# A change to a kernel

A Trainium2 kernel in raw Bass. Each change is traced through the code before it is run; then its result is given, and at the end why.

## The inputs

From the reference program:

~~~python
kernel_name = 'mk_lm_tower_d1_tok_ids512_r4_5c5a82'
~~~

The reference program's inputs, by name, type and shape:

~~~text
x: int32 [16, 512]
L0_tok_W: float32 [128, 50257]
L0_attn_W1: float32 [128, 10]
L0_attn_W2: float32 [10, 128]
L0_ffn_router_w1: float32 [128, 128]
L0_ffn_router_b1: float32 [128]
L0_ffn_router_w2: float32 [8, 128]
L0_ffn_router_b2: float32 [8]
L0_ffn_norm_s_w: float32 [128]
L0_ffn_norm_s_b: float32 [128]
L0_ffn_norm_t_w: float32 [128]
L0_ffn_norm_t_b: float32 [128]
L0_ffn_sp_in_w: float32 [4, 384, 128]
L0_ffn_sp_in_b: float32 [4, 384]
L0_ffn_sp_out_w: float32 [4, 128, 128]
L0_ffn_sp_out_b: float32 [4, 128]
L0_ffn_tq_w: float32 [4, 128, 128]
L0_ffn_tq_b: float32 [4, 128]
L0_ffn_tk_w: float32 [4, 128, 128]
L0_ffn_tk_b: float32 [4, 128]
L0_ffn_tv_w: float32 [4, 128, 128]
L0_ffn_tv_b: float32 [4, 128]
L0_ffn_tp_w: float32 [4, 128, 128]
L0_ffn_tp_b: float32 [4, 128]
L0_ffn_cross_in_w: float32 [384, 128]
L0_ffn_cross_in_b: float32 [384]
L0_ffn_cross_out_w: float32 [128, 128]
L0_ffn_cross_out_b: float32 [128]
L0_ffn_norm_mlp_w: float32 [128]
L0_ffn_norm_mlp_b: float32 [128]
L0_ffn_mlp_w1: float32 [512, 128]
L0_ffn_mlp_b1: float32 [512]
L0_ffn_mlp_w2: float32 [128, 512]
L0_ffn_mlp_b2: float32 [128]
~~~

## The kernel

This version passes the check below. Parts that the changes do not touch are left out, as marked.

~~~python
from contextlib import ExitStack
import concourse.bass as bass
from concourse import mybir
ALU = mybir.AluOpType
ACT = mybir.ActivationFunctionType
AX_X = mybir.AxisListType.X
F32 = mybir.dt.float32
BF16 = mybir.dt.bfloat16
I32 = mybir.dt.int32
U32 = mybir.dt.uint32
P = 128
B, T = 16, 512
NB = T // P
H, HD = 8, 16
K = 4
F = 4 * P
NPART = 3
Q_PARTS = (0, 0, 0, 1, 1, 2)
K_PARTS = (0, 1, 2, 0, 1, 0)
NPROD = len(Q_PARTS)
# ... lines 21 to 24 left out
SCALE = HD ** -0.5
# ... lines 26 to 29 left out
TILES = H * NB
# ... lines 31 to 40 left out
def exists(b):
    return not isinstance(b, int) or 0 <= b < B
# ... lines 43 to 64 left out
def ring_place(kind, b, n, ring):
    steady = {"S": -1, "T": 0, "C": 4}
    u = unit_no(kind, b) if isinstance(b, int) else steady[kind] % 3
    assert 3 * TILES % ring == 0
    return (TILES * u + n) % ring
def at_least(eng, sem, value):
    if not isinstance(value, int) or value > 0:
        eng.wait_ge(sem, value)
def program(nc, x_ids, table, w12, router_w1, router_b1, router_w2, router_b2, norms, s_in, s_out, t_in, t_out,
            c_in, c_out, c_bias, mlp_w1, mlp_b1, mlp_w2, mlp_b2, out):
    out_v = out.rearrange("b (n p) d -> b p n d", p=P)
    with ExitStack() as ctx:
        ident = ctx.enter_context(nc.sbuf_tensor("ident", [P, P], F32))
        low = ctx.enter_context(nc.sbuf_tensor("low", [P, 1], F32))
        high = ctx.enter_context(nc.sbuf_tensor("high", [P, 1], F32))
        eps_t = ctx.enter_context(nc.sbuf_tensor("eps_t", [P, NB], F32))
        minus_half = ctx.enter_context(nc.sbuf_tensor("minus_half", [P, NB], F32))
        norm_cols = ctx.enter_context(nc.sbuf_tensor("norm_cols", [P, 6], F32))
        expert = ctx.enter_context(nc.sbuf_tensor("expert", [1, 2 * B], I32))
        X = ctx.enter_context(nc.sbuf_tensor("X", [P, B * NB, P + 2], F32))
        xhatT = ctx.enter_context(nc.sbuf_tensor("xhatT", [P, B, T], F32))
        psum = ctx.enter_context(nc.psum_tensor("psum", [P, 8, 512], F32))
        scrap = ctx.enter_context(nc.sbuf_tensor("scrap", [1, 1], F32))
        shared = (scrap, ident, low, high, eps_t, minus_half, norm_cols, expert, X, xhatT, psum)
# ... lines 89 to 94 stand in the diff
    return tile[:, bass.ds(NB * b + n, 1), 0:P].rearrange("p o d -> p (o d)")
def embed_and_mix(nc, shared, x_ids, table, w12, router_w1, router_b1, router_w2, router_b2, norms, out_v):
    scrap, ident, low, high, eps_t, minus_half, norm_cols, expert, X, xhatT, psum = shared
    with ExitStack() as ctx:
        def sb(name, shape, dt=F32):
            return ctx.enter_context(nc.sbuf_tensor(name, shape, dt))
        def sem(name):
            return ctx.enter_context(nc.semaphore(name))
# ... lines 103 to 112 left out
        mv = sb("mv", [P, NB, 2])
        std = sb("std", [P, NB])
        rstd = sb("rstd", [P, NB])
        mv2 = sb("mv2", [P, 2, NB, 2])
# ... lines 117 to 122 stand in the diff
        xh = sb("xh", [P, NB, P])
        xT = sb("xT", [P, T])
        parts = sb("parts", [64, NPART, B, T], BF16)
        qsd = sb("qsd", [P, B, T], BF16)
        ksd = sb("ksd", [P, B, T], BF16)
        mx = sb("mx", [P, B * NB])
        ng = sb("ng", [B * NB // 2, 2, P])
        ng_r = sb("ng_r", [B * NB // 2, 2, P])
        ng_p = sb("ng_p", [B * NB // 2, 2, NPART, P], BF16)
# ... lines 132 to 145 left out
        got = [sem("got0"), sem("got1")]
# ... lines 147 to 153 left out
        stacked = sem("stacked")
        scored = sem("scored")
        reduced = sem("reduced")
        max_turned = sem("max_turned")
        neg_step = sem("neg_step")
        rows_in = [sem("rows_in0"), sem("rows_in1")]
# ... lines 160 to 163 left out
        h2_ready = sem("h2_ready")
        h2_saved = sem("h2_saved")
        six2, stats2, var2, rstd2 = sem("six2"), sem("stats2"), sem("var2"), sem("rstd2")
# ... lines 167 to 172 stand in the diff
        pooled_in = sem("pooled_in")
        r_pe, r_act, r_dve = sem("r_pe"), sem("r_act"), sem("r_dve")
# ... lines 175 to 191 stand in the diff
                sp.dma_start(ids[:], x_ids).then_inc(loaded, 16)
                sp.dma_start(w12_t[:], w12).then_inc(loaded, 16)
                sp.dma_start(rw1[:], router_w1).then_inc(loaded, 16)
# ... lines 195 to 198 left out
                def stack(pair):
                    at_least(sp, stacked, 16 * 2 * NPROD * pair)
                    sp.wait_ge(lr_lo, 2 * pair + 2)
                    both = bass.ds(2 * pair, 2)
                    for g in range(NPROD):
                        sp.dma_start(qsd[HD * g:HD * g + HD, both, :], parts[0:HD, Q_PARTS[g], both, :])\
                            .then_inc(stacked, 16)
                        sp.dma_start(ksd[HD * g:HD * g + HD, both, :], parts[32:32 + HD, K_PARTS[g], both, :])\
                            .then_inc(stacked, 16)
                stack(0)
                with sp.Fori(1, B // 2) as pair:
                    stack(pair)
                for half in range(2):
                    sp.wait_ge(neg_step, 5 * half + 5)
                    for k in range(NPART):
                        sp.dma_start(qsd[RA + k:RA + k + 1, B // 2 * half:B // 2 * half + B // 2, :]
                                     .rearrange("o b (n t) -> o (b n) t", t=P), ng_p[:, half, k, :])\
                            .then_inc(rows_in[half], 16)
                with sp.Fori(0, B) as b:
                    sp.wait_ge(h2_ready, b + 1)
                    sp.dma_start(out_v[bass.ds(b, 1), :, :, :].rearrange("b p n d -> p (b n) d"),
                                 h[:, bass.ds(NB * b, NB), :]).then_inc(h2_saved, 16)
# ... lines 221 to 225 left out
            def _(pool):
                nc.gpsimd.memset(ident[:], 0.0)
                nc.gpsimd.memset(mean_col[:], 1.0 / T)
                nc.gpsimd.memset(eps_t[:], EPS)
                nc.gpsimd.memset(minus_half[:], -0.5)
                nc.gpsimd.iota(place[:], pattern=[[1, K]], base=-K, channel_multiplier=0,
                               allow_small_or_imprecise_dtypes=True).then_inc(consts, 1)
                pool.wait_ge(consts, 1)
                nc.gpsimd.affine_select(out=ident[:], in_=ident[:], compare_op=ALU.not_equal, fill=1.0, base=0,
                                        pattern=[[-1, P]], channel_multiplier=1).then_inc(consts, 1)
                pool.wait_ge(loaded, 16 * LOADS)
                def fetch(b):
                    if b >= 2:
                        pool.wait_ge(got[b % 2], 64 * (b // 2))
                    for n in range(NB):
                        nc.gpsimd.indirect_dma_start(
                            h[:, NB * b + n, :], None, table,
                            bass.IndirectOffsetOnAxis(ap=ids[:, NB * b + n:NB * b + n + 1].bitcast(U32), axis=0),
                        ).then_inc(got[b % 2], 16)
                def low_part(b):
                    pool.wait_ge(lr_mid, b + 1)
                    nc.gpsimd.tensor_tensor(parts[:, 2, b, :], rem[:, b, :], parts[:, 1, b, :], ALU.subtract)\
                        .then_inc(lr_lo, 1)
                for b in range(B + LO_LAG):
                    if exists(b):
# ... lines 251 to 267 stand in the diff
                def statistics(source, b, six_ready, stats, mv):
                    for n in range(NB):
                        last = nc.vector.bn_stats(six[:, n, :], source(n))
                    last.then_inc(six_ready, 1)
                    dve.wait_ge(six_ready, b + 1)
                    settle(nc, scrap)
                    for n in range(NB):
                        last = nc.vector.bn_aggr(mv[:, n, :], six[:, n, :])
                    last.then_inc(stats, 1)
                def normalise(to, source, mv, rstd, done):
                    for n in range(NB):
                        last = nc.vector.tensor_scalar(to(n), source(n), mv[:, n, 0:1], rstd[:, n:n + 1],
                                                       ALU.subtract, ALU.mult)
                    last.then_inc(done, 1)
                nc.vector.memset(X[:, :, P:P + 1], 1.0)
                nc.vector.memset(ksd[RA:RA + 32, :, :], 1.0)
                dve.wait_ge(consts, 2)
                nc.vector.tensor_reduce(high[:], ident[:].rearrange("p (j r) -> p j r", r=32)[:, :, HD:32],
# ... lines 286 to 294 stand in the diff
                        dve.wait_ge(scored, b - MAX_LAG + 1)
                        nc.vector.tensor_reduce(mx[:, bass.ds(NB * (b - MAX_LAG), NB)], psum[:, 0:4, :], AX_X, ALU.max)\
                            .then_inc(reduced, 1)
                    if exists(b):
                        dve.wait_ge(std1, b + 1)
                        nc.vector.reciprocal(rstd[:], std[:]).then_inc(rstd1, 1)
                        dve.wait_ge(stats1, b + 1)
                        dve.wait_ge(rstd1, b + 1)
                        at_least(dve, turned1, b - 1)
                        at_least(dve, x_kept, b - 1)
                        normalise(lambda n: xs[:, odd, n, :], lambda n: tokens(h, b, n), mv, rstd, normed1)
                    if exists(b - 1):
                        dve.wait_ge(lr_hi, b)
                        nc.vector.tensor_tensor(rem[:, bass.ds(b - 1, 1), :].rearrange("p o t -> p (o t)"),
                                                psum[0:64, LR, :],
# ... lines 310 to 330 stand in the diff
                        dve.wait_ge(summed, b + 1)
                        sums = psum[:, 4:6, :].rearrange("p a (c e) -> p a c e", c=2)
                        nc.vector.reciprocal(rsum[:].rearrange("p (a c) -> p a c", a=2), sums[:, :, :, P])\
                            .then_inc(recip, 1)
                        dve.wait_ge(recip, b + 1)
                        for n in range(NB):
                            last = nc.vector.scalar_tensor_tensor(
                                out=tokens(h, b, n), in0=sums[:, n // 2, n % 2, 0:P], scalar=rsum[:, n:n + 1],
                                in1=tokens(h, b, n), op0=ALU.mult, op1=ALU.add)
                        last.then_inc(h2_ready, 1)
                        dve.wait_ge(h2_ready, b + 1)
                        settle(nc, scrap)
# ... lines 343 to 351 stand in the diff
                        normalise(lambda n: xs[:, 1 - odd, n, :], lambda n: tokens(h, b - 1, n),
                                  mv2[:, 1 - odd, :, :], rstd2_t[:, 1 - odd, :], x_ready)
                        dve.wait_ge(x_ready, b)
                        settle(nc, scrap)
                        statistics(lambda n: xs[:, 1 - odd, n, :], b - 1, six3, stats3, mv3)
                halves_of_pairs(dve, second_norms, 2, B // 2, B // 2 + 1)
                dve.wait_ge(pooled_in, B)
                nc.vector.tensor_copy(pooled[:], psum[:, POOLED, 0:B]).then_inc(r_dve, 1)
                dve.wait_ge(r_pe, 2)
                nc.vector.tensor_tensor(rl[:], psum[0:B, 1, 0:2 * K], rb2[:], ALU.add).then_inc(r_dve, 1)
# ... lines 362 to 364 left out
                nc.vector.tensor_scalar(rsc[:, 1:2], rsc[:, 0:1], -1.0, None, ALU.mult).then_inc(r_dve, 1)
# ... lines 366 to 368 left out
                nc.vector.tensor_scalar(rl[:], rex[:], rsc[:, 3:4], None, ALU.mult).then_inc(r_dve, 1)
# ... lines 370 to 373 left out
                for a in range(2):
                    last = nc.vector.scalar_tensor_tensor(out=rpen[:, K * a:K * a + K], in0=rl[:, K * a:K * a + K],
                                                          scalar=rsc[:, 4 + a:5 + a], in1=place[:],
                                                          op0=ALU.is_ge, op1=ALU.mult)
# ... lines 378 to 382 left out
                nc.vector.tensor_scalar(rid_i[:], rid[:], float(K), float(K - 1), ALU.add, ALU.min).then_inc(r_dve, 1)
            @block.scalar
            def _(act):
                def factors(b, odd):
                    if exists(b):
                        act.wait_ge(stats1, b + 1)
                        at_least(act, rstd1, b)
                        nc.scalar.activation(std[:], mv[:, :, 1], ACT.Sqrt, bias=eps_t[:, 0:1]).then_inc(std1, 1)
                    if exists(b - 1):
                        act.wait_ge(lr_ready, b)
                        nc.scalar.activation(parts[:, 0, bass.ds(b - 1, 1), :].rearrange("p o t -> p (o t)"),
                                             psum[0:64, LR, :], ACT.Copy).then_inc(lr_hi, 1)
                    if exists(b - 2):
                        act.wait_ge(lr_rem, b - 1)
                        nc.scalar.activation(parts[:, 1, bass.ds(b - 2, 1), :], rem[:, bass.ds(b - 2, 1), :], ACT.Copy)\
                            .then_inc(lr_mid, 1)
                    if exists(b):
                        act.wait_ge(turned1, b + 1)
                        at_least(act, lr_ready, b)
                        nc.scalar.activation(xT[:], psum[:, TURN, :], ACT.Copy).then_inc(xT_ready, 1)
                        act.wait_ge(normed1, b + 1)
                        nc.scalar.activation(X[:, bass.ds(NB * b, NB), 0:P], xs[:, odd, :, :], ACT.Copy)\
                            .then_inc(x_kept, 1)
                halves_of_pairs(act, factors, 1, B // 2, B // 2 + 1)
                def soften(b, odd):
                    act.wait_ge(logits_in, b + 1)
                    at_least(act, summed, b - 1)
                    nc.scalar.activation(probs[:, odd, :, :], psum[:, 0:4, :], ACT.Exp, scale=SCALE_D).then_inc(exped, 1)
                def keep(b, odd):
                    act.wait_ge(x_ready, b + 1)
                    act.wait_ge(summed, b + 1)
                    nc.scalar.activation(X[:, bass.ds(NB * b, NB), 0:P], xs[:, odd, :, :], ACT.Copy).then_inc(x_stored, 1)
# ... lines 415 to 425 stand in the diff
                nc.scalar.activation(rh[:], psum[:, 0, 0:B], ACT.Gelu, bias=rb1[:]).then_inc(r_act, 1)
                act.wait_ge(r_dve, 4)
                nc.scalar.activation(rex[:], rl[:], ACT.Exp, bias=rsc[:, 1:2], accum_out=rsc[:, 2:3]).then_inc(r_act, 1)
            @block.tensor
# ... lines 430 to 436 stand in the diff
                        for n in range(NB):
                            last = nc.tensor.transpose(psum[:, TURN, P * n:P * n + P], xs[:, odd, n, :], ident[:])
# ... lines 439 to 446 stand in the diff
                                psum[:, n, :], qsd[0:RA, bass.ds(c, 1), P * n:P * n + P].rearrange("p o t -> p (o t)"),
                                ksd[0:RA, bass.ds(c, 1), :].rearrange("p o t -> p (o t)"), start=True, stop=True)
                        last.then_inc(scored, 1)
                    if exists(b):
                        pe.wait_ge(xT_ready, b + 1)
# ... lines 452 to 463 stand in the diff
                        last = nc.tensor.matmul(
                            psum[:, n, :], ksd[0:RB, bass.ds(b, 1), P * n:P * n + P].rearrange("p o t -> p (o t)"),
                            qsd[0:RB, bass.ds(b, 1), :].rearrange("p o t -> p (o t)"), start=True, stop=True)
                    last.then_inc(logits_in, 1)
                def mix(b, odd):
                    pe.wait_ge(exped, b + 1)
                    at_least(pe, h2_ready, b)
                    for n in range(NB):
                        for s in range(NB):
                            last = nc.tensor.matmul(
                                psum[:, 4 + n // 2, 256 * (n % 2):256 * (n % 2) + P + 1],
                                probs[:, odd, s, P * n:P * n + P],
                                X[:, bass.ds(NB * b + s, 1), 0:P + 1].rearrange("p o d -> p (o d)"),
                                start=(s == 0), stop=(s == NB - 1))
                    last.then_inc(summed, 1)
                def turn(b, odd):
                    pe.wait_ge(x_ready, b + 1)
                    for n in range(NB):
                        last = nc.tensor.matmul(psum[:, POOLED, bass.ds(b, 1)], xs[:, odd, n, :], mean_col[:],
                                                start=(n == 0), stop=(n == NB - 1))
                    last.then_inc(pooled_in, 1)
                    pe.wait_ge(xh_ready, b + 1)
                    at_least(pe, xhatT_kept, b)
                    for n in range(NB):
# ... lines 488 to 505 stand in the diff
                pe.wait_ge(r_act, 1)
                nc.tensor.matmul(psum[0:B, 1, 0:2 * K], rh[:], rw2[:], start=True, stop=True).then_inc(r_pe, 1)
def attend(nc, shared, s_in, s_out, t_in, t_out, c_in, c_out, c_bias):
    scrap, ident, low, high, eps_t, minus_half, norm_cols, expert, X, xhatT, psum = shared
    with ExitStack() as ctx:
        def sb(name, shape, dt=F32):
            return ctx.enter_context(nc.sbuf_tensor(name, shape, dt))
        def sem(name):
            return ctx.enter_context(nc.semaphore(name))
        KINDS = "STC"
# ... lines 516 to 524 left out
        mx = {k: sb(f"mx_{k}", [P, TILES]) for k in KINDS}
# ... lines 526 to 534 left out
        ng = sb("ng2", [TILES, P])
        ng_r = sb("ng2_r", [TILES, P])
        ng_p = sb("ng2_p", [TILES, NPART, P], BF16)
# ... lines 538 to 559 left out
        rows_in = {k: sem(f"rows_in_{k}") for k in KINDS}
        scored = sem("scored2")
        reduced = sem("reduced2")
        neg_step = sem("neg_step2")
# ... lines 564 to 599 left out
            return P * (tile // 4 % NB) if kind == "T" else 0
# ... lines 601 to 612 left out
        with nc.Block() as block:
            @block.sync
            def _(sp):
                for tile, source in ((w_in["C"], c_in), (w_out["C"], c_out), (ob, c_bias)):
                    sp.dma_start(tile[:], source).then_inc(w_fixed, 16)
                def weights(kind, b, tile, packs, done, use):
# ... lines 619 to 623 left out
                    sp.dma_start(tile[:], packs[bass.ds(e, 1), :, :].rearrange("o p n -> p (o n)")).then_inc(done, 16)
# ... lines 625 to 634 left out
                def slot_program(i, slot):
                    (kn, bn), _, (kb, bb), _ = units(i, slot)
                    if exists(bb):
                        sp.wait_ge(neg_step, 5 * (unit_no(kb, bb) + 1))
                        for k in range(NPART):
                            sp.dma_start(qs[kb][RA + k:RA + k + 1, :, :].rearrange("o h (n t) -> o (h n) t", t=P),
                                         ng_p[:, k, :]).then_inc(rows_in[kb], 16)
# ... lines 642 to 653 left out
            def _(pool):
# ... lines 655 to 664 left out
                def affine(to, b, norm, name):
                    number = input_no(name, b)
                    at_least(pool, affine_done, number)
                    w, s = (norm_cols[:, c:c + 1].broadcast_to([P, T]) for c in (2 * norm, 2 * norm + 1))
                    nc.gpsimd.tensor_tensor(scaled[:], xhatT[:, bass.ds(b, 1), :].rearrange("p o t -> p (o t)"), w,
                                            ALU.mult).then_inc(scaled_in, 1)
                    pool.wait_ge(scaled_in, number + 1)
                    nc.gpsimd.tensor_tensor(to[:], scaled[:], s, ALU.add).then_inc(affine_done, 1)
# ... lines 673 to 684 left out
                def slot_program(i, slot):
# ... lines 686 to 695 left out
                    if exists(bo):
# ... lines 697 to 700 left out
                        nc.gpsimd.tensor_tensor(oT[:], u_all[:], s_recip[:], ALU.mult).then_inc(o_ready, 1)
# ... lines 702 to 713 left out
            def _(dve):
                for k in KINDS:
                    nc.vector.memset(ks[k][RA:P, :, :], 1.0)
                nc.vector.tensor_copy(ident_bf[:], ident[:]).then_inc(consts, 1)
                dve.wait_ge(ones_in, 1)
                def reduce(kind, b, n):
# ... lines 720 to 722 left out
                    nc.vector.tensor_reduce(mx[kind][:, n:n + 1], psum[:, ring_place(kind, b, n, RL), 0:last_key], AX_X, ALU.max)\
                        .then_inc(reduced, 1)
                def negate(kind, b):
                    u = unit_no(kind, b)
                    dve.wait_ge(desk_full, desk_use("m" + kind, b) + 1)
                    nc.vector.tensor_scalar(ng[:], desk[0:TILES, 0:P], -1.0, None, ALU.mult).then_inc(desk_free, 1)
                    dve.wait_ge(desk_free, desk_use("m" + kind, b) + 1)
                    if before(kind, b):
                        pk, pb = before(kind, b)
                        dve.wait_ge(rows_in[pk], 16 * NPART * (pb + 1))
                    nc.vector.tensor_copy(ng_p[:, 0, :], ng[:]).then_inc(neg_step, 1)
                    dve.wait_ge(neg_step, 5 * u + 1)
                    nc.vector.tensor_tensor(ng_r[:], ng[:], ng_p[:, 0, :], ALU.subtract).then_inc(neg_step, 1)
                    dve.wait_ge(neg_step, 5 * u + 2)
                    nc.vector.tensor_copy(ng_p[:, 1, :], ng_r[:]).then_inc(neg_step, 1)
                    dve.wait_ge(neg_step, 5 * u + 3)
                    nc.vector.tensor_tensor(ng_p[:, 2, :], ng_r[:], ng_p[:, 1, :], ALU.subtract).then_inc(neg_step, 2)
# ... lines 740 to 755 left out
                def merge(kind, b):
# ... lines 757 to 762 left out
                    nc.vector.scalar_tensor_tensor(out=s_all[:], in0=sums, scalar=low[:], in1=s_low[:],
                                                   op0=ALU.mult, op1=ALU.add).then_inc(high_out, 1)
# ... lines 765 to 786 left out
                                nc.vector.scalar_tensor_tensor(out=t_outT[:], in0=desk, scalar=w_out["T"][:, O_B:O_B + 1],
                                                               in1=xres[:], op0=ALU.add, op1=ALU.add)\
# ... lines 789 to 798 left out
            def _(act):
                def project(kind, b, c):
# ... lines 801 to 808 left out
                    if before(kind, b):
                        pk, pb = before(kind, b)
                        act.wait_ge(stack_in[pk], 16 * 2 * NPROD * (pb + 1))
# ... lines 812 to 817 left out
                def exponential(kind, b, n):
# ... lines 819 to 823 left out
                    nc.scalar.activation(probs[:, n // 4 % 2, n % 4, t0:T], psum[:, LOGITS + ring_place(kind, b, n, RC), t0:T], ACT.Exp,
                                         scale=SCALE).then_inc(exped, 1)
                def reciprocal(kind, b):
# ... lines 827 to 831 left out
                    nc.scalar.activation(s_recip[:], s_log[:], ACT.Exp, scale=-1.0).then_inc(recip, 1)
                def slot_program(i, slot):
                    (kn, bn), _, (kb, bb), (ko, bo) = units(i, slot)
                    for n in range(TILES):
# ... lines 836 to 845 left out
                        if n == 28 and exists(bb):
# ... lines 847 to 850 left out
                            nc.scalar.activation(s_low[:], sums, ACT.Copy, scale=high[:]).then_inc(low_out, 1)
# ... lines 852 to 870 left out
            def _(pe):
# ... lines 872 to 894 left out
                def score(kind, b, n):
                    u = unit_no(kind, b)
                    if n == 0:
                        pe.wait_ge(stack_in[kind], 16 * 2 * NPROD * (b + 1))
# ... lines 899 to 907 left out
                def logits(kind, b, n):
                    u = unit_no(kind, b)
                    if n == 0:
                        pe.wait_ge(rows_in[kind], 16 * NPART * (b + 1))
# ... lines 912 to 949 left out
                def slot_program(i, slot):
                    (kn, bn), (ka, ba), (kb, bb), (ko, bo) = units(i, slot)
                    for n in range(TILES):
                        if exists(ba):
                            score(ka, ba, n)
                        if n == 1 and exists(bb):
                            pe.wait_ge(reduced, TILES * (unit_no(kb, bb) + 1))
                            at_least(pe, desk_free, desk_use("m" + kb, bb))
                            nc.tensor.transpose(desk[0:TILES, 0:P], mx[kb][:], ident[:]).then_inc(desk_full, 1)
# ... lines 959 to 975 left out
def feed_forward(nc, shared, mlp_w1, mlp_b1, mlp_w2, mlp_b2, out_v):
    scrap, ident, low, high, eps_t, minus_half, norm_cols, expert, X, xhatT, psum = shared
    with ExitStack() as ctx:
        def sb(name, shape, dt=F32):
            return ctx.enter_context(nc.sbuf_tensor(name, shape, dt))
        def sem(name):
            return ctx.enter_context(nc.semaphore(name))
        w1 = sb("w1", [P, F])
        b1 = sb("b1", [P, F // P])
        w2 = sb("w2", [P, F // P, P])
        b2 = sb("b2", [P, P])
        six = sb("six3", [P, NB, 6])
        mv = sb("mv3", [P, NB, 2])
        vare = sb("vare3", [P, NB])
# ... lines 990 to 996 stand in the diff
        loaded = sem("loaded3")
        h2_in = [sem("h2_in0"), sem("h2_in1")]
        six_r, stats, var, root = sem("six_r"), sem("stats_r"), sem("var_r"), sem("root_r")
        normed, turned, hT_ready = sem("normed_r"), sem("turned_r"), sem("hT_ready")
        up_done, gelu_done, down_done = sem("up_done"), sem("gelu_done"), sem("down_done")
        base_a, base_b = sem("base_a"), sem("base_b")
        y_ready = sem("y_ready")
        stored = [sem("stored0"), sem("stored1")]
        TURN, DOWN = 0, 5
        with nc.Block() as block:
            @block.sync
            def _(sp):
                for tile, source in ((w1, mlp_w1), (b1, mlp_b1), (w2, mlp_w2), (b2, mlp_b2)):
                    sp.dma_start(tile[:], source).then_inc(loaded, 16)
                def fetch(b, odd):
                    sp.dma_start(h2[:, odd, :, :], out_v[bass.ds(b, 1), :, :, :].rearrange("b p n d -> p (b n) d"))\
                        .then_inc(h2_in[odd], 16)
                fetch(0, 0)
                fetch(1, 1)
                def store(b, odd):
                    sp.wait_ge(y_ready, b + 1)
                    sp.dma_start(out_v[bass.ds(b, 1), :, :, :].rearrange("b p n d -> p (b n) d"), y[:, odd, :, :])\
                        .then_inc(stored[odd], 16)
                with sp.Fori(0, B // 2 - 1) as pair:
                    for odd in range(2):
                        b = 2 * pair + odd
                        sp.wait_ge(base_a, b + 1)
                        fetch(b + 2, odd)
                        store(b, odd)
                for odd in range(2):
                    store(B - 2 + odd, odd)
                sp.wait_ge(stored[0], 8 * B)
                sp.wait_ge(stored[1], 8 * B)
# ... lines 1030 to 1055 stand in the diff
                    dve.wait_ge(six_r, b + 1)
                    settle(nc, scrap)
# ... lines 1058 to 1063 stand in the diff
                    for n in range(NB):
# ... lines 1065 to 1106 stand in the diff
                def turn(b):
                    pe.wait_ge(normed, b + 1)
                    at_least(pe, hT_ready, b)
                    for n in range(NB):
                        last = nc.tensor.transpose(psum[:, TURN, P * n:P * n + P], xs[:, n, :], ident[:])
# ... lines 1112 to 1139 stand in the diff
    from concourse.bass_utils import run_bass_kernel_spmd
    a = {k.removeprefix("L0_").removeprefix("ffn_"): np.asarray(v) for k, v in inputs.items()}
    rows = np.arange(P).reshape(GQ, 4, HD).transpose(1, 0, 2).reshape(P)
# ... lines 1143 to 1145 left out
    def spread(row):
        return np.broadcast_to(row, (P, P))
# ... lines 1148 to 1154 left out
    given = {
# ... lines 1156 to 1161 left out
        "router_b2": np.broadcast_to(a["router_b2"], (B, 2 * K)),
# ... lines 1163 to 1185 left out
~~~

## The check

Each version is built for the chip and then run in the instruction-level simulator with its race detector on. The run must end, and the outputs must be finite and agree with the reference within bounds. A version can fail by a data race, a semaphore race, a deadlock, NaN or inf, wrong values, a read of memory that it has not written, or a refusal by the build. The simulator fills memory that was never written with NaN and refuses most reads of bytes that still belong to an earlier tile. The race detector takes semaphore waits and drains, with what follows from them, as order. Queue order serves between TensorE's matmuls and transposes, except in the row-tile case below; on another engine it does not order a compute instruction's write after an earlier compute instruction's read, whatever the distance. It also counts as data races, when nothing orders them, two engines on one PSUM bank and 32-partition quadrant, reads included; two matmuls from different row tiles of one tiling mode into one bank and quadrant; and two Pool instructions in which different Q7 cores both read or both write the same 16 partitions, the cores being counted from each operand's start partition. A wait on an engine's compute instruction covers its earlier compute instructions. Most reads of SBUF or PSUM bytes last written under another tensor's name are refused, padding included.

## Change 1, to the kernel above

~~~diff
--- before.py
+++ after.py
@@ -89,6 +89,18 @@
         embed_and_mix(nc, shared, x_ids, table, w12, router_w1, router_b1, router_w2, router_b2, norms, out_v)
         attend(nc, shared, s_in, s_out, t_in, t_out, c_in, c_out, c_bias)
         feed_forward(nc, shared, mlp_w1, mlp_b1, mlp_w2, mlp_b2, out_v)
+def halves_of_pairs(eng, body, peeled, steady, last):
+    for pair in range(peeled):
+        body(2 * pair, 0)
+        body(2 * pair + 1, 1)
+    with eng.Fori(peeled, steady) as pair:
+        body(2 * pair, 0)
+        body(2 * pair + 1, 1)
+    for pair in range(steady, last):
+        body(2 * pair, 0)
+        body(2 * pair + 1, 1)
+def pair_of(b, odd):
+    return b // 2 if isinstance(b, int) else (b - odd) // 2
 def settle(nc, scrap):
     nc.vector.memset(scrap[:], 0.0)
 def tokens(tile, b, n):
@@ -117,6 +129,7 @@
         rstd2_t = sb("rstd2_t", [P, 2, NB])
         mv3 = sb("mv3_t", [P, NB, 2])
         rstd3_t = sb("rstd3_1", [P, NB])
+        shift3 = sb("shift3", [P, NB])
         vare2 = sb("vare2", [P, NB])
         vare3 = sb("vare3_t", [P, NB])
         xs = sb("xs", [P, 2, NB, P])
@@ -167,6 +180,7 @@
         x_ready = sem("x_ready")
         x_stored = sem("x_stored")
         six3, stats3, var3, rstd3 = sem("six3"), sem("stats3"), sem("var3"), sem("rstd3")
+        shift_ready = sem("shift_ready")
         xh_ready = sem("xh_ready")
         turned2 = sem("turned2")
         xhatT_kept = sem("xhatT_kept")
@@ -175,17 +189,8 @@
         expert_in = sem("expert_in")
         MAXIMA, LR, TURN, POOLED = 4, 5, 6, 7
         LOADS = 7
+        HALF_AT = B
         LO_LAG, SCORE_LAG, MAX_LAG = 4, 6, 7
-        def halves_of_pairs(eng, body, peeled, steady, last):
-            for pair in range(peeled):
-                body(2 * pair, 0)
-                body(2 * pair + 1, 1)
-            with eng.Fori(peeled, steady) as pair:
-                body(2 * pair, 0)
-                body(2 * pair + 1, 1)
-            for pair in range(steady, last):
-                body(2 * pair, 0)
-                body(2 * pair + 1, 1)
         with nc.Block() as block:
             @block.sync
             def _(sp):
@@ -251,17 +256,19 @@
                         fetch(b)
                     if exists(b - LO_LAG):
                         low_part(b - LO_LAG)
-                def root(stats, var, done, number, mv, vare, rstd):
+                def root(stats, var, done, number, mv, vare, rstd, used=None):
                     pool.wait_ge(stats, number + 1)
                     at_least(pool, done, number)
                     nc.gpsimd.tensor_tensor(vare[:], mv[:, :, 1], eps_t[:], ALU.add).then_inc(var, 1)
                     pool.wait_ge(var, number + 1)
+                    if used:
+                        at_least(pool, used, number)
                     nc.gpsimd.tensor_tensor(rstd, vare[:], minus_half[:], ALU.pow).then_inc(done, 1)
                 def roots(b, odd):
                     if exists(b):
                         root(stats2, var2, rstd2, b, mv2[:, odd, :, :], vare2, rstd2_t[:, odd, :])
                     if exists(b - 1):
-                        root(stats3, var3, rstd3, b - 1, mv3[:], vare3, rstd3_t[:])
+                        root(stats3, var3, rstd3, b - 1, mv3[:], vare3, rstd3_t[:], xh_ready)
                 halves_of_pairs(pool, roots, 1, B // 2, B // 2 + 1)
             @block.vector
             def _(dve):
@@ -286,9 +293,25 @@
                                         mybir.AxisListType.XY, ALU.add).then_inc(halves, 1)
                 dve.wait_ge(halves, 1)
                 nc.vector.tensor_scalar(low[:], high[:], -1.0, 1.0, ALU.mult, ALU.add)
+                def negate(half):
+                    dve.wait_ge(max_turned, half + 1)
+                    nc.vector.tensor_scalar(ng[:, half, :], psum[0:B * NB // 2, MAXIMA, 0:P], -1.0, None, ALU.mult)\
+                        .then_inc(neg_step, 1)
+                    dve.wait_ge(neg_step, 5 * half + 1)
+                    nc.vector.tensor_copy(ng_p[:, half, 0, :], ng[:, half, :]).then_inc(neg_step, 1)
+                    dve.wait_ge(neg_step, 5 * half + 2)
+                    nc.vector.tensor_tensor(ng_r[:, half, :], ng[:, half, :], ng_p[:, half, 0, :], ALU.subtract)\
+                        .then_inc(neg_step, 1)
+                    dve.wait_ge(neg_step, 5 * half + 3)
+                    nc.vector.tensor_copy(ng_p[:, half, 1, :], ng_r[:, half, :]).then_inc(neg_step, 1)
+                    dve.wait_ge(neg_step, 5 * half + 4)
+                    nc.vector.tensor_tensor(ng_p[:, half, 2, :], ng_r[:, half, :], ng_p[:, half, 1, :], ALU.subtract)\
+                        .then_inc(neg_step, 1)
                 def first_norm(b, odd):
-                    if exists(b):
-                        dve.wait_ge(got[odd], 64 * (b // 2 if isinstance(b, int) else (b - odd) // 2) + 64)
+                    if isinstance(b, int) and b == HALF_AT + 1:
+                        negate(0)
+                    if exists(b):
+                        dve.wait_ge(got[odd], 64 * pair_of(b, odd) + 64)
                         settle(nc, scrap)
                         statistics(lambda n: tokens(h, b, n), b, six1, stats1, mv)
                     if exists(b - MAX_LAG):
@@ -310,21 +333,6 @@
                                                 parts[:, 0, bass.ds(b - 1, 1), :].rearrange("p o t -> p (o t)"),
                                                 ALU.subtract).then_inc(lr_rem, 1)
                 halves_of_pairs(dve, first_norm, (MAX_LAG + 1) // 2, B // 2, (B + MAX_LAG + 1) // 2)
-                def negate(half):
-                    dve.wait_ge(max_turned, half + 1)
-                    nc.vector.tensor_scalar(ng[:, half, :], psum[0:B * NB // 2, MAXIMA, 0:P], -1.0, None, ALU.mult)\
-                        .then_inc(neg_step, 1)
-                    dve.wait_ge(neg_step, 5 * half + 1)
-                    nc.vector.tensor_copy(ng_p[:, half, 0, :], ng[:, half, :]).then_inc(neg_step, 1)
-                    dve.wait_ge(neg_step, 5 * half + 2)
-                    nc.vector.tensor_tensor(ng_r[:, half, :], ng[:, half, :], ng_p[:, half, 0, :], ALU.subtract)\
-                        .then_inc(neg_step, 1)
-                    dve.wait_ge(neg_step, 5 * half + 3)
-                    nc.vector.tensor_copy(ng_p[:, half, 1, :], ng_r[:, half, :]).then_inc(neg_step, 1)
-                    dve.wait_ge(neg_step, 5 * half + 4)
-                    nc.vector.tensor_tensor(ng_p[:, half, 2, :], ng_r[:, half, :], ng_p[:, half, 1, :], ALU.subtract)\
-                        .then_inc(neg_step, 1)
-                negate(0)
                 negate(1)
                 def second_norms(b, odd):
                     if exists(b):
@@ -343,9 +351,11 @@
                         statistics(lambda n: tokens(h, b, n), b, six2, stats2, mv2[:, odd, :, :])
                     if exists(b - 2):
                         dve.wait_ge(rstd3, b - 1)
-                        at_least(dve, turned2, b - 2)
-                        normalise(lambda n: xh[:, n, :], lambda n: xs[:, odd, n, :], mv3, rstd3_t, xh_ready)
+                        at_least(dve, xh_ready, b - 2)
+                        nc.vector.scalar_tensor_tensor(out=shift3[:], in0=mv3[:, :, 0], scalar=-1.0, in1=rstd3_t[:],
+                                                       op0=ALU.mult, op1=ALU.mult).then_inc(shift_ready, 1)
                     if exists(b - 1):
+                        at_least(dve, xh_ready, b - 2)
                         dve.wait_ge(rstd2, b)
                         at_least(dve, pooled_in, b - 2)
                         at_least(dve, x_stored, b - 2)
@@ -415,11 +425,20 @@
                     act.wait_ge(turned2, b + 1)
                     nc.scalar.activation(xhatT[:, bass.ds(b, 1), :].rearrange("p o t -> p (o t)"),
                                          psum[:, TURN, :], ACT.Copy).then_inc(xhatT_kept, 1)
+                def again(b, odd):
+                    act.wait_ge(shift_ready, b + 1)
+                    at_least(act, turned2, b)
+                    for n in range(NB):
+                        last = nc.scalar.activation(xh[:, n, :], xs[:, odd, n, :], ACT.Identity,
+                                                    bias=shift3[:, n:n + 1], scale=rstd3_t[:, n:n + 1])
+                    last.then_inc(xh_ready, 1)
                 def soften_and_keep(b, odd):
                     if exists(b + 1):
                         soften(b + 1, 1 - odd)
                     if exists(b - 3):
                         keep(b - 3, 1 - odd)
+                    if exists(b - 2):
+                        again(b - 2, odd)
                 soften(0, 0)
                 halves_of_pairs(act, soften_and_keep, 2, B // 2 - 1, B // 2 + 2)
                 act.wait_ge(r_pe, 1)
@@ -430,7 +449,15 @@
             def _(pe):
                 pe.wait_ge(consts, 2)
                 pe.wait_ge(loaded, 16 * LOADS)
+                def turn_maxima(half):
+                    pe.wait_ge(reduced, B // 2 * half + B // 2)
+                    at_least(pe, neg_step, 5 * half)
+                    nc.tensor.transpose(psum[0:B * NB // 2, MAXIMA, 0:P],
+                                        mx[:, B * NB // 2 * half:B * NB // 2 * (half + 1)], ident[:])\
+                        .then_inc(max_turned, 1)
                 def factors(b, odd):
+                    if isinstance(b, int) and b == HALF_AT:
+                        turn_maxima(0)
                     if exists(b):
                         pe.wait_ge(normed1, b + 1)
                         at_least(pe, xT_ready, b)
@@ -439,8 +466,7 @@
                         last.then_inc(turned1, 1)
                     if exists(b - SCORE_LAG):
                         c = b - SCORE_LAG
-                        pair = c // 2 if isinstance(c, int) else (c - odd) // 2
-                        pe.wait_ge(stacked, 16 * 2 * NPROD * (pair + 1))
+                        pe.wait_ge(stacked, 16 * 2 * NPROD * (pair_of(c, odd) + 1))
                         at_least(pe, reduced, c)
                         for n in range(NB):
                             last = nc.tensor.matmul(
@@ -452,12 +478,7 @@
                         at_least(pe, lr_rem, b)
                         nc.tensor.matmul(psum[0:64, LR, :], w12_t[:], xT[:], start=True, stop=True).then_inc(lr_ready, 1)
                 halves_of_pairs(pe, factors, (SCORE_LAG + 1) // 2, B // 2, (B + SCORE_LAG + 1) // 2)
-                for half in range(2):
-                    pe.wait_ge(reduced, B // 2 * half + B // 2)
-                    at_least(pe, neg_step, 5 * half)
-                    nc.tensor.transpose(psum[0:B * NB // 2, MAXIMA, 0:P],
-                                        mx[:, B * NB // 2 * half:B * NB // 2 * (half + 1)], ident[:])\
-                        .then_inc(max_turned, 1)
+                turn_maxima(1)
                 def logits(b):
                     at_least(pe, exped, b)
                     for n in range(NB):
@@ -488,18 +509,19 @@
                         last = nc.tensor.transpose(psum[:, TURN, P * n:P * n + P], xh[:, n, :], ident[:])
                     last.then_inc(turned2, 1)
                 def mix_and_turn(b, odd):
+                    if isinstance(b, int) and b == B // 2 - 3:
+                        pe.wait_ge(rows_in[1], 16 * NPART)
                     if exists(b + 1):
                         logits(b + 1)
                     if exists(b):
                         mix(b, odd)
                     if exists(b - 3):
                         turn(b - 3, 1 - odd)
-                for half in range(2):
-                    pe.wait_ge(rows_in[half], 16 * NPART)
+                pe.wait_ge(rows_in[0], 16 * NPART)
                 pe.wait_ge(x_kept, B)
                 pe.wait_ge(neg_step, 6)
                 logits(0)
-                halves_of_pairs(pe, mix_and_turn, 2, B // 2 - 1, B // 2 + 2)
+                halves_of_pairs(pe, mix_and_turn, 3, B // 2 - 1, B // 2 + 2)
                 pe.wait_ge(r_dve, 1)
                 pe.wait_ge(exped, B)
                 nc.tensor.matmul(psum[:, 0, 0:B], rw1[:], pooled[:], start=True, stop=True).then_inc(r_pe, 1)
@@ -990,7 +1012,7 @@
         rstd = sb("rstd3_t", [P, NB])
         xs = sb("xs3", [P, NB, P])
         hT = sb("hT", [P, T])
-        gT = sb("gT", [P, F // P, T])
+        gT = sb("gT", [P, 2, F // P, T])
         h2 = sb("h2", [P, 2, NB, P])
         base = sb("base", [P, NB, P])
         y = sb("y", [P, 2, NB, P])
@@ -1030,26 +1052,25 @@
             @block.gpsimd
             def _(pool):
                 pool.wait_ge(loaded, 64)
-                def sequence(b, odd, pair):
-                    pool.wait_ge(stats, b + 1)
-                    nc.gpsimd.tensor_tensor(vare[:], mv[:, :, 1], eps_t[:], ALU.add).then_inc(var, 1)
-                    pool.wait_ge(var, b + 1)
-                    nc.gpsimd.tensor_tensor(rstd[:], vare[:], minus_half[:], ALU.pow).then_inc(root, 1)
-                    pool.wait_ge(h2_in[odd], 16 * pair + 16)
-                    at_least(pool, y_ready, b)
-                    nc.gpsimd.tensor_tensor(base[:], h2[:, odd, :, :], X[:, bass.ds(NB * b, NB), 0:P], ALU.add)\
-                        .then_inc(base_a, 1)
-                    pool.wait_ge(base_a, b + 1)
-                    nc.gpsimd.tensor_tensor(base[:], base[:], b2[:].unsqueeze(1).broadcast_to([P, NB, P]), ALU.add)\
-                        .then_inc(base_b, 1)
-                for odd in range(2):
-                    sequence(odd, odd, 0)
-                with pool.Fori(1, B // 2) as pair:
-                    for odd in range(2):
-                        sequence(2 * pair + odd, odd, pair)
+                def sequence(b, odd):
+                    if exists(b):
+                        pool.wait_ge(stats, b + 1)
+                        nc.gpsimd.tensor_tensor(vare[:], mv[:, :, 1], eps_t[:], ALU.add).then_inc(var, 1)
+                        pool.wait_ge(var, b + 1)
+                        nc.gpsimd.tensor_tensor(rstd[:], vare[:], minus_half[:], ALU.pow).then_inc(root, 1)
+                    if exists(b - 3):
+                        c = b - 3
+                        pool.wait_ge(h2_in[1 - odd], 16 * pair_of(c, 1 - odd) + 16)
+                        at_least(pool, y_ready, c)
+                        nc.gpsimd.tensor_tensor(base[:], h2[:, 1 - odd, :, :], X[:, bass.ds(NB * c, NB), 0:P], ALU.add)\
+                            .then_inc(base_a, 1)
+                        pool.wait_ge(base_a, c + 1)
+                        nc.gpsimd.tensor_tensor(base[:], base[:], b2[:].unsqueeze(1).broadcast_to([P, NB, P]), ALU.add)\
+                            .then_inc(base_b, 1)
+                halves_of_pairs(pool, sequence, 2, B // 2, B // 2 + 2)
             @block.vector
             def _(dve):
-                def normalise(b):
+                def statistics(b):
                     for n in range(NB):
                         last = nc.vector.bn_stats(six[:, n, :], tokens(X, b, n))
                     last.then_inc(six_r, 1)
@@ -1058,6 +1079,7 @@
                     for n in range(NB):
                         last = nc.vector.bn_aggr(mv[:, n, :], six[:, n, :])
                     last.then_inc(stats, 1)
+                def normalise(b):
                     dve.wait_ge(stats, b + 1)
                     dve.wait_ge(root, b + 1)
                     at_least(dve, turned, b)
@@ -1065,42 +1087,37 @@
                         last = nc.vector.tensor_scalar(xs[:, n, :], tokens(X, b, n), mv[:, n, 0:1], rstd[:, n:n + 1],
                                                        ALU.subtract, ALU.mult)
                     last.then_inc(normed, 1)
-                def finish(b, odd, pair):
+                def finish(b, odd):
                     dve.wait_ge(down_done, b + 1)
                     dve.wait_ge(base_b, b + 1)
-                    at_least(dve, stored[odd], 16 * pair)
+                    at_least(dve, stored[odd], 16 * pair_of(b, odd))
                     nc.vector.tensor_tensor(y[:, odd, :, :], base[:], psum[:, DOWN, :]
                                             .rearrange("p (n d) -> p n d", n=NB), ALU.add).then_inc(y_ready, 1)
                 def scale_shift(b):
                     dve.wait_ge(turned, b + 1)
-                    at_least(dve, up_done, b)
+                    at_least(dve, up_done, F // P * b)
                     nc.vector.tensor_scalar(hT[:], psum[:, TURN, :], norm_cols[:, 4:5], norm_cols[:, 5:6],
                                             ALU.mult, ALU.add).then_inc(hT_ready, 1)
-                def pass_of(pair, odd):
-                    normalise(2 * pair + odd + 1)
-                    scale_shift(2 * pair + odd + 1)
-                    finish(2 * pair + odd, odd, pair)
-                normalise(0)
-                scale_shift(0)
-                pass_of(0, 0)
-                pass_of(0, 1)
-                with dve.Fori(1, B // 2 - 1) as pair:
-                    pass_of(pair, 0)
-                    pass_of(pair, 1)
-                pass_of(B // 2 - 1, 0)
-                finish(B - 1, 1, B // 2 - 1)
+                def stages(b, odd):
+                    if exists(b):
+                        statistics(b)
+                    if exists(b - 1):
+                        scale_shift(b - 1)
+                    if exists(b):
+                        normalise(b)
+                    if exists(b - 3):
+                        finish(b - 3, 1 - odd)
+                halves_of_pairs(dve, stages, 3, B // 2, B // 2 + 2)
             @block.scalar
             def _(act):
                 act.wait_ge(loaded, 64)
-                def gelu(b):
-                    act.wait_ge(up_done, b + 1)
-                    at_least(act, down_done, b)
+                def gelu(b, odd):
+                    at_least(act, down_done, b - 1)
                     for f in range(F // P):
-                        last = nc.scalar.activation(gT[:, f, :], psum[:, 1 + f, :], ACT.Gelu, bias=b1[:, f:f + 1])
-                    last.then_inc(gelu_done, 1)
-                gelu(0)
-                with act.Fori(1, B) as b:
-                    gelu(b)
+                        act.wait_ge(up_done, F // P * b + f + 1)
+                        nc.scalar.activation(gT[:, odd, f, :], psum[:, 1 + f, :], ACT.Gelu, bias=b1[:, f:f + 1])\
+                            .then_inc(gelu_done, 1)
+                halves_of_pairs(act, gelu, 1, B // 2, B // 2)
             @block.tensor
             def _(pe):
                 pe.wait_ge(loaded, 64)
@@ -1112,28 +1129,26 @@
                     last.then_inc(turned, 1)
                 def up(b):
                     pe.wait_ge(hT_ready, b + 1)
-                    at_least(pe, gelu_done, b)
                     for f in range(F // P):
-                        last = nc.tensor.matmul(psum[:, 1 + f, :], w1[:, P * f:P * f + P], hT[:], start=True, stop=True)
-                    last.then_inc(up_done, 1)
-                def down(b):
-                    pe.wait_ge(gelu_done, b + 1)
+                        at_least(pe, gelu_done, F // P * (b - 1) + f + 1)
+                        nc.tensor.matmul(psum[:, 1 + f, :], w1[:, P * f:P * f + P], hT[:], start=True, stop=True)\
+                            .then_inc(up_done, 1)
+                def down(b, odd):
+                    pe.wait_ge(gelu_done, F // P * b + F // P)
                     at_least(pe, y_ready, b)
                     for n in range(NB):
                         for f in range(F // P):
-                            last = nc.tensor.matmul(psum[:, DOWN, P * n:P * n + P], gT[:, f, P * n:P * n + P],
+                            last = nc.tensor.matmul(psum[:, DOWN, P * n:P * n + P], gT[:, odd, f, P * n:P * n + P],
                                                     w2[:, f, :], start=(f == 0), stop=(f == F // P - 1))
                     last.then_inc(down_done, 1)
-                turn(0)
-                up(0)
-                turn(1)
-                down(0)
-                with pe.Fori(1, B - 1) as b:
-                    up(b)
-                    turn(b + 1)
-                    down(b)
-                up(B - 1)
-                down(B - 1)
+                def stages(b, odd):
+                    if exists(b):
+                        turn(b)
+                    if exists(b - 2):
+                        down(b - 2, odd)
+                    if exists(b - 1):
+                        up(b - 1)
+                halves_of_pairs(pe, stages, 2, B // 2, B // 2 + 1)
 def kernel(**inputs):
     import numpy as np
     from concourse import bacc
~~~

### Trace

1. The hunks, in order.
- `halves_of_pairs` moves to module level, and `pair_of` is new.
- Buffer `shift3` [P, NB] and semaphore `shift_ready` are new, and `HALF_AT = B`.
- Pool `root` gains `used`; the third-norm root passes `xh_ready`.
- DVE: `negate(0)` moves into `first_norm` at b = 17. `second_norms` computes `shift3` instead of writing `xh`.
- ACT: `again` writes `xh` and increments `xh_ready`.
- PE: `turn_maxima(0)` moves to b = 16 (bank 4). `rows_in[1]` is waited at b = 5, and `mix_and_turn` peels 3 pairs.
- `feed_forward`: `gT` is doubled; Pool, DVE, ACT and PE loops are re-staged; `up_done` and `gelu_done` count per f.

2. Maxima placement. PE `factors` runs `halves_of_pairs(pe, factors, 3, 8, 11)`: b = 0..5, a loop over 6..15, then 16..21. So b == 16 is a Python int and `turn_maxima(0)` is emitted once. DVE runs (4, 8, 12): 0..7, 8..15, 16..23, so `negate(0)` at 17 is also emitted once. Can they block each other? The transpose needs `reduced` >= 8, which DVE reaches at b = 14 (sequence 7). PE at b = 15 needs `reduced` 9 and `lr_rem` 15, both from DVE at b = 15. DVE at b = 16 needs `scored` 10, from PE at 15. DVE at 17 then needs `max_turned` 1, from the start of PE 16. No cycle.

3. Bytes of that move. The transpose reads `mx` columns 0..31 while DVE writes columns 32..63, which are disjoint. Bank 4 is rewritten by `turn_maxima(1)` after `neg_step` >= 5, all of `negate(0)`. `mix(0)` writes bank 4 after `pe.wait_ge(neg_step, 6)`, the read in `negate(1)`. The thresholds 5*half+1..+4 still match, because half 0 gives exactly 5. Logits overwrite banks 0..3 after `reduced` 16, held inside `turn_maxima(1)`.

4. Does PE read `qsd` rows of the second half too early? `mix_and_turn` runs (3, 7, 10): ints 0..5, loop 6..13, ints 14..19. At b = 5 the wait `rows_in[1]` >= 48 is emitted, then `logits(6)`. `logits(8)` comes at b = 7. SP issues those DMAs after `neg_step` 10, which needs only `max_turned` 2, issued earlier on PE. The DMA writes b = 8..15 while PE reads b < 8: different bytes.

5. `shift3`. At DVE trip b, `wait_ge(rstd3, b - 1)` covers Pool's root for b-2, which itself waited `stats3`, so the DVE-written `mv3` is visible despite the skill's warning (VectorE page) that a same-engine read after write needs a semaphore. The write over an old `shift3` follows `xh_ready` >= b-2, the end of `again(b-3)`. `mv3` is rewritten later in the trip by `bn_aggr`. Is the shift's read of it ordered first? `dve.wait_ge(x_ready, b)` waits on a later DVE instruction and so covers the shift. The operands are SBUF at partition 0, shapes [P, 4], scalar -1.0: legal. Every byte of `shift3` is written before ACT reads it.

6. `again(b - 2, odd)` on ACT. b and b-2 share parity, so `xs[:, odd]` is sequence b-2. ACT computes func(scale*in + bias), with [P, 1] pointers allowed by the Trainium skill's ScalarE page: x*rstd - mean*rstd, the same value. `shift_ready` follows both `x_ready` and `rstd3`, so inputs are present. `xh` is reused after `turned2` >= b-2.
Overwriting readers: DVE writes `xs[:, 1-odd]` (b-1 over b-3) after `xh_ready`, `pooled_in` and `x_stored` >= b-2, which covers the three readers on ACT and PE. Pool overwrites `rstd3_t` for number after `xh_ready` >= number; that ACT step had waited on the DVE shift, so both readers are done.

7. Cycle test at trip b. The DVE shift (b-2) needs `rstd3` b-1 from Pool `roots(b-1)`, and `xh_ready` b-2 from ACT trip b-1. ACT trip b: `soften(b+1)` needs PE `logits(b+1)` of trip b; `keep(b-3)` needs `turned2` b-2 from PE trip b; `again(b-2)` needs the DVE shift of trip b. PE trip b `turn(b-3)` needs `xh_ready` b-2, from ACT trip b-1. DVE's second part needs `x_stored` b-2, from `keep(b-3)`, which does not need DVE trip b beyond what is issued. Pool `roots(b)` does root2 before the new `xh_ready` b-1 wait, so `rstd2` b+1 is not held up. It progresses.
Ends: ACT (2, 7, 10) does `again` at b = 2..17, sequences 0..15. DVE (2, 8, 9) does shifts at b = 2..17. All 16 match.

8. `feed_forward` on DVE, trips (3, 8, 10) = 0..19. `statistics(b)` now runs before `scale_shift(b-1)`. Is `mv` overwritten while in use? Pool's read for b-1 is covered by `root` >= b, waited in `normalise(b-1)`; DVE's own read by the wait `six_r` >= b+1 before `bn_aggr`. `six` is rewritten after `normalise(b-1)` waited on `stats` b. Pool overwrites `vare` and `rstd` for b after `stats` b+1, which covers `normalise(b-1)` and, through its `root` wait, the earlier pow.
`hT`: `scale_shift(c)` waits `up_done` >= 4c, exactly all matmuls of `up(c-1)`. TURN bank 0 alternates by `turned` and `hT_ready`.

9. Per-f counts. `up(b)` writes bank 1+f after `gelu_done` >= 4(b-1)+f+1; for b = 0 the values are -3..0, so no wait. `gelu` waits `up_done` >= 4b+f+1 for that very bank, so PE and ACT are never in one bank together. For b = 2, `gelu` writes `gT[:, 0]` after `down_done` >= 1, i.e. `down(0)`. `down(b-2, odd)` uses the same parity and waits 4(b-2)+4.

10. Deadlock by hand in `feed_forward`. PE trip b: `turn(b)` needs `normed` b+1 and `hT_ready` b, both from DVE trip b before its finish. `down(b-2)` needs gelu b-2 (up at PE trip b-1) and `y_ready` b-2 from `finish(b-3)`, DVE trip b. That finish needs `down_done` b-2 from PE trip b-1, and `base_b` b-2 from Pool trip b, which needs `stats` b+1 and `y_ready` b-3. DVE trip b `scale_shift(b-1)` needs `up_done` 4(b-1), from PE trip b-1. It closes in order. Last trips: `up(15)` at 16, `down(15)` at 17, Pool base and finish of 15 at 18.

11. `pair_of(c, 1 - odd)`: odd = 0 gives pair-2 and odd = 1 gives pair-1, which match c = 2*pair-3 and 2*pair-2. `h2_in`, `stored` and `h2` slots therefore use c's parity. SP still refetches after `base_a` b+1.

12. Space. `gT` grows by 8 KiB in a phase whose visible tensors (`X` 33,280 B, `xhatT` 32,768 B, `gT` 16,384 B, some 20 KiB more) are far below 208 KiB. `shift3` adds 16 B to the embed phase; its full total rests on left-out lines.

13. Weighing. The riskiest new access is ACT's read of `xs` and `rstd3_t` in `again`, beside DVE and Pool rewrites; `at_least(dve, xh_ready, b - 2)` and `used` close it. No fault was found; the forecast is a pass, with residual doubt on unseen space.

Verdict before the run: it passes the check (chance of passing: 88 in 100).

### Result

The version passed the check.

## Why change 1 passed

A near version failed with a data race:

~~~text
RaceCondition: Single-core race (core 0)
WRITE(rstd3_1) without proper synchronization with prior op READ(rstd3_1) which is Activation instruction #85, but this WRITE is only synchronized with Activation instructions through #83.
Prior Instruction I-1429 : ACT Activation wait:S[shift_ready]>=1 out=[dt.float32@xh_set:[[512, 128], [1, 128]]] in=[dt.float32@xs_set:[[1024, 128], [1, 128]], dt.float32@shift3_set:[[4, 128], [1, 1]], dt.float32@rstd3_1_set:[[4, 128], [1, 1]], 0] func=ActivationFunctionType.Identity 
[cut]
~~~

From that version to this one:

~~~diff
--- before.py
+++ after.py
@@ -257,9 +257,11 @@
                     if exists(b - LO_LAG):
                         low_part(b - LO_LAG)
-                def root(stats, var, done, number, mv, vare, rstd):
+                def root(stats, var, done, number, mv, vare, rstd, used=None):
                     pool.wait_ge(stats, number + 1)
                     at_least(pool, done, number)
                     nc.gpsimd.tensor_tensor(vare[:], mv[:, :, 1], eps_t[:], ALU.add).then_inc(var, 1)
                     pool.wait_ge(var, number + 1)
+                    if used:
+                        at_least(pool, used, number)
                     nc.gpsimd.tensor_tensor(rstd, vare[:], minus_half[:], ALU.pow).then_inc(done, 1)
                 def roots(b, odd):
@@ -267,5 +269,5 @@
                         root(stats2, var2, rstd2, b, mv2[:, odd, :, :], vare2, rstd2_t[:, odd, :])
                     if exists(b - 1):
-                        root(stats3, var3, rstd3, b - 1, mv3[:], vare3, rstd3_t[:])
+                        root(stats3, var3, rstd3, b - 1, mv3[:], vare3, rstd3_t[:], xh_ready)
                 halves_of_pairs(pool, roots, 1, B // 2, B // 2 + 1)
             @block.vector
~~~

The easiest place to break is `rstd3_t`, buffer `rstd3_1`. It has one slot and is rewritten by Pool's `nc.gpsimd.tensor_tensor(rstd, vare[:], minus_half[:], ALU.pow)`. The change gives it a second reader: ACT's `again` reads it as `scale=rstd3_t[:, n:n + 1]`.

Before the change only DVE read it, in the normalisation that wrote `xh`. Pool's `stats3` wait covered that read, because the read preceded those statistics on DVE.

With ACT reading, `stats3` is not enough. In DVE trip b, `at_least(dve, xh_ready, b - 2)` covers ACT only through `again(b - 3)`. The statistics of b-1 then release Pool to overwrite the value that `again(b - 2)` may still be reading.

`at_least(pool, used, number)`, with `xh_ready` as `used`, closes this: at number b-1 it waits until `again(b - 2)` has finished.

The near version lacks exactly that wait. Its message names a WRITE of `rstd3_1` after an ACT read, I-1429 (`wait:S[shift_ready]>=1`), ordered only through ACT #83 while the read is #85. The writer is not named; likely it is Pool's pow for sequence 1, against `again(0)`.

The deciding rule is the check's: a write after another engine's read needs order from a semaphore wait or a drain. The architecture page likewise says engines run in parallel and synchronise only through semaphores.

The trace in hindsight. The forecast was right. Step 6 decided it: `xh_ready` >= number before the pow, with that ACT step having waited on the DVE shift, covers both readers of `rstd3_t`. The near version's message confirms that this is the risky access. Step 12 left the embed phase's space to left-out lines; the build's acceptance settles that. The pass also agrees with steps 7 and 10, which found no waiting cycle in the second norms or in `feed_forward`, in the simulator only; a chip run is not run.

To carry over. When a step that reads a single-slot buffer moves to another engine, recheck the buffer's writer: a wait that covered the old reader may reach the new one only an iteration too early, so the writer needs a wait that covers the new reader too.
